# A change to a kernel

A Trainium2 kernel in raw Bass. Each change is traced through the code before it is run; then its result is given, and at the end why.

## The inputs

From the reference program:

~~~python
kernel_name = 'mk_macaron_d2_jaxref_r8_be6ae6'
~~~

The reference program's inputs, by name, type and shape:

~~~text
L0_attn_x: float32 [16, 512, 128]
L0_attn_WQ: float32 [128, 128]
L0_attn_WK: float32 [128, 128]
L0_attn_WV: float32 [128, 128]
L0_ffn_Wg: float32 [128, 8]
L0_ffn_bg: float32 [8]
L0_ffn_W1: float32 [8, 128, 512]
L0_ffn_b1: float32 [8, 512]
L0_ffn_W2: float32 [8, 512, 128]
L0_ffn_b2: float32 [8, 128]
L1_attn_W_in: float32 [512, 128]
L1_attn_conv_w1: float32 [256, 4]
L1_attn_conv_b1: float32 [256]
L1_attn_conv_w2: float32 [256, 4]
L1_attn_conv_b2: float32 [256]
L1_attn_conv_gates: float32 [2]
L1_attn_W_x: float32 [96, 256]
L1_attn_W_dt: float32 [256, 64]
L1_attn_b_dt: float32 [256]
L1_attn_A_log: float32 [256, 16]
L1_attn_D_param: float32 [256]
L1_attn_W_out: float32 [128, 256]
L1_ffn_gate_w: float32 [128, 8]
L1_ffn_w1: float32 [8, 128, 512]
L1_ffn_b1: float32 [8, 512]
L1_ffn_w2: float32 [8, 512, 128]
L1_ffn_b2: float32 [8, 128]
L1_ffn_gamma: float32 [128]
L1_ffn_beta: float32 [128]
~~~

## The kernel

This version passes the check below. Parts that the changes do not touch are left out, as marked.

~~~python
import concourse.bass as bass
from concourse import mybir
from contextlib import ExitStack
F32 = mybir.dt.float32
BF16 = mybir.dt.bfloat16
I32 = mybir.dt.int32
U32 = mybir.dt.uint32
ALU = mybir.AluOpType
ACT = mybir.ActivationFunctionType
AX = mybir.AxisListType
P = 128
BATCH, SEQ, D = 16, 512, 128
TOKENS = BATCH * SEQ
TILES = TOKENS // P
SEQ_TILES = SEQ // P
EXPERTS, TOPK, HIDDEN = 8, 2, 512
FT = HIDDEN // P
BLOCK = 256
BANK = 512
RING = 4
# ... lines 21 to 33 left out
PACK = HIDDEN + FT * D + FT
EPS = 1e-5
NEG = -1e30
SCALE = D ** -0.5
INNER, STATES, RANK, TAPS = 256, 16, 64, 4
DT = INNER // P
PAD = 2 * (TAPS - 1)
class Chain:
    def __init__(self, eng, sem):
        self.eng, self.sem, self.n, self.base = eng, sem, 0, None
    def turn(self, i, per, turns):
        self.base, self.start, self.per, self.turns = i * per, self.n, per, turns
# ... lines 46 to 49 left out
    def __call__(self, ins):
        ins.then_inc(self.sem, 1)
        self.n += 1
        self.eng.wait_ge(self.sem, self.n if self.base is None else self.base + self.n)
class Core:
    pass
class Stage:
    def __init__(self, nc, name):
        self.nc, self.name, self.ctx, self.sems = nc, name, ExitStack(), []
    def sem(self, n):
        self.sems.append(self.nc.alloc_semaphore(f"{self.name}_{n}"))
        return self.sems[-1]
    def sb(self, n, shape, dtype=F32):
        return self.ctx.enter_context(self.nc.sbuf_tensor(f"{self.name}_{n}", shape, dtype))
    def pb(self, n, shape, dtype=F32):
        return self.ctx.enter_context(self.nc.psum_tensor(f"{self.name}_{n}", shape, dtype))
    def block(self):
        return self.ctx.enter_context(self.nc.Block())
    def __enter__(self):
        return self
    def __exit__(self, *error):
        self.ctx.__exit__(*error)
        if error[0] is None:
            self.nc.clear_and_free_semaphores(self.sems)
            self.nc.all_engine_barrier()
# ... lines 75 to 82 stand in the diff
        if chain is not None:
            chain.turn(i, links, turns)
        body(i * 2 + 3, 1, i + 1, False, False)
# ... lines 86 to 92 stand in the diff
        self.asked, self.logged, self.rooted, self.begun = (st.sem(f"{name}_{n}") for n in ("asked", "logged", "rooted", "begun"))
        self.stats = st.sb(f"{name}_stats", [P, tiles, 6])
        self.scaled = st.sem(f"{name}_scaled")
        self.mean, self.odd, self.var, self.shift = (st.sb(f"{name}_{n}", [P, tiles]) for n in ("mean", "odd", "var", "shift"))
        self.shifted, self.root, self.newton, self.rstd = (st.sb(f"{name}_{n}", [P, self.w, tiles]) for n in ("shifted", "root", "newton", "rstd"))
    def dve_stats(self, nc, chain, s):
        chain.eng.sem_inc(self.begun, 1)
        st, m, o, v = self.stats, self.mean, self.odd, self.var
        for j in range(self.tiles):
            last = nc.vector.bn_stats(st[:, j, :], rows_of(self.k.X, s * self.tiles + j))
        chain(last)
        nc.vector.tensor_tensor(m[:, :], st[:, :, 1], st[:, :, 4], ALU.add)
        nc.vector.tensor_tensor(v[:, :], st[:, :, 2], st[:, :, 5], ALU.add)
        chain(nc.vector.tensor_tensor(o[:, :], st[:, :, 1], st[:, :, 4], ALU.subtract))
        nc.vector.tensor_scalar(m[:, :], m[:, :], 0.5, None, ALU.mult)
        chain(nc.vector.scalar_tensor_tensor(out=o[:, :], in0=o[:, :], scalar=0.25, in1=o[:, :], op0=ALU.mult, op1=ALU.mult))
        chain(nc.vector.scalar_tensor_tensor(out=v[:, :], in0=v[:, :], scalar=1.0 / D, in1=o[:, :], op0=ALU.mult, op1=ALU.add))
        last = nc.vector.tensor_scalar(self.shifted[:, 0, :], v[:, :], EPS, None, ALU.add)
        if self.w == 2:
            last = nc.vector.tensor_scalar(self.shifted[:, 1, :], v[:, :], 1.0 + EPS, EPS * EPS, ALU.mult, ALU.add)
        last.then_inc(self.asked, 1)
    def act_root(self, nc, act, s):
        act.wait_ge(self.asked, s + 1)
        nc.scalar.activation(self.root[:, :, :], self.shifted[:, :, :], ACT.Ln).then_inc(self.logged, 1)
        act.wait_ge(self.logged, s + 1)
        nc.scalar.activation(self.root[:, :, :], self.root[:, :, :], ACT.Exp, scale=-0.5).then_inc(self.rooted, 1)
    def dve_finish(self, nc, dve, chain, s):
        dve.wait_ge(self.rooted, s + 1)
        chain(nc.vector.scalar_tensor_tensor(out=self.newton[:, :, :], in0=self.root[:, :, :], scalar=-0.5, in1=self.root[:, :, :], op0=ALU.mult, op1=ALU.mult))
        chain(nc.vector.tensor_tensor(self.newton[:, :, :], self.newton[:, :, :], self.shifted[:, :, :], ALU.mult))
        chain(nc.vector.scalar_tensor_tensor(out=self.rstd[:, :, :], in0=self.newton[:, :, :], scalar=1.5, in1=self.root[:, :, :], op0=ALU.add, op1=ALU.mult))
    def dve_scales(self, nc):
        return nc.vector.scalar_tensor_tensor(out=self.shift[:, :], in0=self.mean[:, :], scalar=-1.0, in1=self.rstd[:, self.w - 1, :], op0=ALU.mult, op1=ALU.mult)
    def act_apply(self, nc, act, out, s):
        act.wait_ge(self.scaled, s + 1)
        for j in range(self.tiles):
            last = nc.scalar.activation(out[:, j, 0:D], rows_of(self.k.X, s * self.tiles + j), ACT.Identity, bias=self.shift[:, j:j + 1], scale=self.rstd[:, self.w - 1, j:j + 1])
        return last
    def dve_apply(self, nc, out, s):
        for j in range(self.tiles):
            last = nc.vector.tensor_scalar(out[:, j, 0:D], rows_of(self.k.X, s * self.tiles + j), self.mean[:, j:j + 1],
                                           self.rstd[:, self.w - 1, j:j + 1], ALU.subtract, ALU.mult)
        return last
class Router:
    def __init__(self, st, k, first, psT, psL, psP, tiles=SEQ_TILES, whole=False):
        self.k, self.first, self.psT, self.psL, self.psP = k, first, psT, psL, psP
        T = self.tiles = tiles
        self.whole, sets = whole, TILES // tiles if whole else 2
        self.copies = TOPK * tiles
        self.norm = Norm(st, k, "r", double=not first, tiles=tiles)
        self.normed, self.flipped, self.turned, self.scored, self.centred = map(st.sem, ("r_normed", "r_flipped", "r_turned", "r_scored", "r_centred"))
        self.exped, self.chosen, self.placed, self.rowed, self.taken = map(st.sem, ("r_exped", "r_chosen", "r_placed", "r_rowed", "r_taken"))
        self.scattered = [st.sem(f"r_scattered{i}") for i in range(1 if whole else 2)]
        self.zeroed, self.tabled = st.sem("r_zeroed"), st.sem("r_tabled")
        self.xn = st.sb("r_xn", [P, sets, T, ROW])
        self.xnT = st.sb("r_xnT", [P, T * P])
        self.L, self.prob, self.work = (st.sb(f"r_{n}", [P, T, EXPERTS]) for n in ("L", "prob", "work"))
        self.top, self.inv = st.sb("r_top", [P, T]), st.sb("r_inv", [P, T])
        self.pv = st.sb("r_pv", [P, 2, T])
        self.hot = st.sb("r_hot", [P, T, TOPK * EXPERTS])
        self.hot_bf = st.sb("r_hot_bf", [P, T, TOPK * EXPERTS], BF16)
        self.pos = st.sb("r_pos", [P, T, TOPK * EXPERTS])
        self.run = st.sb("r_run", [P, TOPK * EXPERTS])
        self.row = st.sb("r_row", [P, T, TOPK])
        self.idx = st.sb("r_idx", [P, sets, T * TOPK], I32)
    def four(self, s):
        return bass.ds(s * self.tiles, self.tiles)
    def free(self, eng, b, turn):
        if not self.whole and not (isinstance(turn, int) and turn == 0):
            eng.wait_ge(self.scattered[b], turn * (self.copies * 16))
# ... lines 163 to 178 stand in the diff
        k, n = self.k, self.norm
        n.dve_finish(nc, dve, chain, s)
        self.free(dve, b, turn)
        nc.vector.tensor_scalar(self.xn[:, b, :, D], k.token[:, self.four(s)], 1.0, None, ALU.mult)
        last = n.dve_apply(nc, self.xn[:, b, :, :], s)
        last.then_inc(self.normed, 1)
        if not self.first:
            chain(nc.vector.scalar_tensor_tensor(out=n.odd[:, :], in0=n.mean[:, :], scalar=-0.5, in1=n.rstd[:, 0, :], op0=ALU.mult, op1=ALU.mult))
            chain(nc.vector.tensor_scalar(n.rstd[:, 0, :], n.rstd[:, 0, :], 0.5, 1.0, ALU.mult, ALU.add))
            for j in range(self.tiles):
                x = rows_of(k.X, s * self.tiles + j)
                last = nc.vector.tensor_scalar(x, x, n.rstd[:, 0, j:j + 1], n.odd[:, j:j + 1], ALU.mult, ALU.add)
            chain(last)
    def pe_1(self, nc, pe, s, b):
        self.pe_1a(nc, pe, s, b)
        self.pe_1b(nc, pe, s, b)
    def pe_1a(self, nc, pe, s, b):
        psT = self.psT(b)
        pe.wait_ge(self.normed, s + 1)
        for j in range(self.tiles):
            last = nc.tensor.transpose(psT[:, j * P:(j + 1) * P], self.xn[:, b, j, 0:D], self.k.ident[:, :])
        last.then_inc(self.flipped, 1)
    def pe_1b(self, nc, pe, s, b):
        psL = self.psL(b)
        pe.wait_ge(self.turned, s + 1)
        for j in range(self.tiles):
            last = nc.tensor.matmul(psL[:, j * EXPERTS:(j + 1) * EXPERTS], self.xnT[:, j * P:(j + 1) * P], self.k.gate_w[:, 0 if self.first else 1, :], start=True, stop=True)
        last.then_inc(self.scored, 1)
    def act_1(self, nc, act, s, b):
        act.wait_ge(self.flipped, s + 1)
        if self.first:
            nc.scalar.activation(self.xnT[:, :], self.psT(b), ACT.Copy).then_inc(self.turned, 1)
        else:
            nc.scalar.activation(self.xnT[:, :], self.psT(b), ACT.Identity, scale=self.k.gamma[:, :], bias=self.k.beta[:, :]).then_inc(self.turned, 1)
# ... lines 213 to 216 left out
    def dve_2a(self, nc, dve, chain, s, b):
        L, src = self.L, self.psL(b)[:, 0:self.tiles * EXPERTS].rearrange("p (t e) -> p t e", t=self.tiles)
        dve.wait_ge(self.scored, s + 1)
        if self.first:
            chain(nc.vector.tensor_tensor(L[:, :, :], src, self.k.bg[:, :].rearrange("p (a e) -> p a e", a=1).to_broadcast([P, self.tiles, EXPERTS]), ALU.add))
            src = L[:, :, :]
        chain(nc.vector.tensor_reduce(self.top[:, :], src, AX.X, ALU.max))
        nc.vector.tensor_tensor(L[:, :, :], src, self.wide(self.top[:, :]), ALU.subtract).then_inc(self.centred, 1)
    def act_2(self, nc, act, s):
        act.wait_ge(self.centred, s + 1)
        nc.scalar.activation(self.prob[:, :, :], self.L[:, :, :], ACT.Exp).then_inc(self.exped, 1)
    def dve_2b(self, nc, dve, chain, s, b):
        k, prob, work, hot = self.k, self.prob, self.work, self.hot[:, :, :]
        rank = k.small[:, 0:EXPERTS].rearrange("p (a e) -> p a e", a=1).to_broadcast([P, self.tiles, EXPERTS])
        dve.wait_ge(self.exped, s + 1)
# ... lines 232 to 245 left out
    def pe_2(self, nc, pe, s, b):
        psP, W, T = self.psP(b), TOPK * EXPERTS, self.tiles
        pe.wait_ge(self.chosen, s + 1)
        for j in range(T + 1):
            for i in range(j):
                last = nc.tensor.matmul(psP[:, j * W:(j + 1) * W], self.k.ones[:, :], self.hot_bf[:, i, :], start=(i == 0), stop=(j == T and i == T - 1))
            if j < T:
                last = nc.tensor.matmul(psP[:, j * W:(j + 1) * W], self.k.before[:, :], self.hot_bf[:, j, :], start=(j == 0), stop=True)
        last.then_inc(self.placed, 1)
    def dve_2c(self, nc, dve, chain, s, b):
        k, W, T = self.k, TOPK * EXPERTS, self.tiles
        psP, pos = self.psP(b), self.pos
        dve.wait_ge(self.placed, s + 1)
        chain(nc.vector.tensor_tensor(pos[:, :, :], psP[:, 0:T * W].rearrange("p (t c) -> p t c", t=T), self.all4(self.run[:, :]), ALU.add))
        nc.vector.tensor_tensor(self.run[:, :], psP[:, T * W:(T + 1) * W], self.run[:, :], ALU.add)
        chain(nc.vector.tensor_tensor(pos[:, :, :], pos[:, :, :], self.hot[:, :, :], ALU.mult))
        chain(nc.vector.tensor_reduce(self.row[:, :, :], pos[:, :, :].rearrange("p t (c e) -> p t c e", c=TOPK), AX.X, ALU.add))
        nc.vector.tensor_copy(self.idx[:, b, :], self.row[:, :, :].rearrange("p t c -> p (t c)")).then_inc(self.rowed, 1)
# ... lines 264 to 270 stand in the diff
        self.last_row = pool.to_reg(DUMP - 1)
    def pool(self, pool, s, b):
        for i in range(self.copies):
            self.pool_one(pool, s, b, i)
    def pool_one(self, pool, s, b, i):
        if i == 0:
            pool.wait_ge(self.rowed, s + 1)
            pool.sem_inc(self.taken, 1)
        pool.indirect_dma_start(out=self.k.xslots[:, :], out_offset=bass.IndirectOffsetOnAxis(ap=self.idx[:, b, i:i + 1].bitcast(U32), axis=0),
                                in_=self.xn[:, b, i // 2, :], in_offset=None, bounds_check=self.last_row, oob_is_err=False).then_inc(self.scattered[0 if self.whole else b], 16)
    def dve_tables(self, nc, dve, chain, st):
        k, E = self.k, EXPERTS
        names = "n1 start length nblk end before ones".split()
        n1, start, length, nblk, end, before, ones = (st.sb(f"r_{n}", [P, E]) for n in names)
        count_i = st.sb("r_count_i", [P, E], I32)
        owner, late = (st.sb(f"r_{n}", [P, NBLK, E]) for n in ("owner", "late"))
# ... lines 287 to 346 left out
class Take:
    def __init__(self, st, k, source, tiles=SEQ_TILES):
        self.k, self.tiles, self.source = k, tiles, source
        self.arrived = [st.sem(f"t_arrived{i}") for i in range(2)]
        self.taken, self.summed = st.sem("t_taken"), st.sem("t_summed")
        self.rows = st.sb("t_rows", [P, 2, tiles, TOPK * D])
    def load(self, eng, s):
        n = TOPK * self.tiles * P
        if s >= 2:
            eng.wait_ge(self.taken, s - 1)
        rows = self.source[s * n:(s + 1) * n, :].rearrange("(t p c) d -> p t (c d)", p=P, c=TOPK)
        eng.dma_start(self.rows[:, s % 2, :, :], rows).then_inc(self.arrived[s % 2], 16)
    def pe(self, nc, pe, s, b, turn, out):
# ... lines 360 to 364 left out
        last.then_inc(self.summed, 1)
    def dve_sum(self, nc, dve, s, total):
        x = self.k.X[:, bass.ds(s * self.tiles, self.tiles), :]
        dve.wait_ge(self.summed, s + 1)
        nc.vector.tensor_tensor(x, x, total, ALU.add).then_inc(self.taken, 1)
        dve.wait_ge(self.taken, s + 1)
    def dve(self, nc, dve, chain, s, b, turn):
        x = self.k.X[:, bass.ds(s * self.tiles, self.tiles), :]
        dve.wait_ge(self.arrived[b], turn * 16 + 16)
        for c in range(TOPK):
            chain(nc.vector.tensor_tensor(x, x, self.rows[:, b, :, c * D:(c + 1) * D], ALU.add))
        dve.sem_inc(self.taken, 1)
def plain_stage(nc, k, name, source, route, out=None, blank=()):
    routing = route is not None
    tiles = 2 * SEQ_TILES if routing else SEQ_TILES
    steps = TILES // tiles
    with Stage(nc, name) as st:
        gather = source is not None
        G = Take(st, k, source, tiles) if gather else None
        blanked = st.sem("blanked")
        linked, cleared, added = st.sem("linked"), st.sem("cleared"), st.sem("added")
        if routing:
            psT, psL, psP = st.pb("psT", [P, tiles * P]), st.pb("psL", [P, 2, BANK]), st.pb("psP", [P, BANK])
# ... lines 388 to 390 left out
            nothing = st.sb("nothing", [P, BLOCK])
        saved = st.sem("saved")
        block = st.block()
        def order(eng, head, tail, chain=None, links=0):
# ... lines 395 to 404 left out
        def _(dve):
# ... lines 406 to 411 left out
            def head(s, b, turn):
                if gather:
# ... lines 414 to 417 left out
                    if not routing:
                        dve.sem_inc(added, 1)
# ... lines 420 to 422 left out
            def tail(s, b):
# ... lines 424 to 427 left out
            links = (2 if gather else 0) + (sum(R.links()) + 4 if routing else 0)
# ... lines 429 to 431 left out
        if routing:
            @block.scalar
            def _(act):
# ... lines 435 to 444 left out
            def _(pe):
                order(pe, lambda s, b, turn: R.pe_1(nc, pe, s, b), lambda s, b: R.pe_2(nc, pe, s, b))
        if routing:
            @block.gpsimd
            def _(pool):
# ... lines 450 to 453 left out
        def _(sp):
# ... lines 455 to 459 left out
        if out is not None:
            @block.scalar
            def _(act):
                for s in range(BATCH):
                    act.wait_ge(added, s + 1)
                    act.dma_start(out[s * SEQ:(s + 1) * SEQ, :].rearrange("(t p) d -> p t d", p=P), k.X[:, s * 4:s * 4 + 4, :]).then_inc(saved, 16)
                act.wait_ge(saved, BATCH * 16)
def load_stage(nc, k, x, consts, l0_bg, gate_w, gamma, beta):
    with Stage(nc, "load") as st:
# ... lines 469 to 475 left out
        def _(pool):
# ... lines 477 to 479 left out
        def _(sp):
# ... lines 481 to 488 left out
        def _(act):
# ... lines 490 to 493 left out
        def _(dve):
# ... lines 495 to 503 left out
def blocks_stage(nc, k, name, pack, down_bias, gelu, target, affine=False):
    with Stage(nc, name) as st:
        sem, sb, pb = st.sem, st.sb, st.pb
# ... lines 507 to 511 left out
        W = sb("W", [P, RING, PACK])
# ... lines 513 to 524 left out
        def turns(eng, one):
# ... lines 526 to 534 left out
        def _(sp):
            def load(j, q, waits):
# ... lines 537 to 544 left out
                sp.dma_start(W[:, q, :], pack[bass.ds(e, 1), :, :].rearrange("a p n -> (a p) n")).then_inc(w_ready[q], 16)
# ... lines 546 to 552 left out
        def _(pool):
            last_row = pool.to_reg(NOWHERE - 1)
            def one(j, q, t):
                pool.wait_ge(y_ready, j + 1)
                pool.sem_inc(sent, 1)
# ... lines 558 to 564 left out
        def _(pe):
# ... lines 566 to 570 left out
            def one(j, q, t):
# ... lines 572 to 574 left out
                for f in range(FT):
                    nc.tensor.matmul(psH[:, f, 0:BLOCK], W[:, q, f * P:(f + 1) * P], xT[:, b, :], start=True, stop=True).then_inc(h_summed, 1)
# ... lines 577 to 589 left out
        def _(act):
            with act.Fori(0, TURNS) as t:
                for q in range(RING):
                    b = q % 2
                    for f in range(FT):
                        act.wait_ge(h_summed, (t * RING + q) * FT + f + 1)
                        nc.scalar.activation(H[:, b, f, :], psH[:, f, 0:BLOCK], gelu, bias=W[:, q, HIDDEN + FT * D + f:HIDDEN + FT * D + f + 1]).then_inc(h_ready, 1)
        @block.vector
        def _(dve):
# ... lines 599 to 626 left out
            meant(0, 0, 0)
            turns(dve, one)
def attention_stage(nc, k, wqkv, source):
    with Stage(nc, "att") as st:
        sem, sb, pb = st.sem, st.sb, st.pb
        w_ready, linked, normed, flipped, turned, q_summed, k_summed, v_summed, qk_ready, v_ready = map(
            sem, ("w_ready", "linked", "normed", "flipped", "turned", "q_summed", "k_summed", "v_summed", "qk_ready", "v_ready"))
        scored, topped, exped, p_flipped, p_turned, summed, added, holed, cleared = map(
            sem, ("scored", "topped", "exped", "p_flipped", "p_turned", "summed", "added", "holed", "cleared"))
        W = sb("W", [P, 3, P])
        xn = sb("xn", [P, 4, D])
        xnT = sb("xnT", [P, SEQ])
# ... lines 639 to 651 stand in the diff
        R = Router(st, k, True, lambda b: psT[:, :], lambda b: psR[:, 0:4 * EXPERTS], lambda b: psR[:, 256:])
        block = st.block()
        ST = SEQ_TILES
        @block.sync
        def _(sp):
            sp.dma_start(W[:, :, :], wqkv).then_inc(w_ready, 16)
# ... lines 658 to 818 stand in the diff
            R.dve_tables(nc, dve, chain, st)
CONV_STEPS = {1: ((0, (0, 1)),), 2: ((0, (2, 3)),), 3: ((1, (0, 1, 2)),), 4: ((1, (3,)), (2, (0, 1))), 5: ((2, (2, 3)), (3, (0,))),
              6: ((3, (1, 2, 3)),), 7: ((4, (0,)), (5, (0,)))}
EMPTY_STEPS = {2: (0,), 4: (1,), 5: (2,), 7: (3,), 8: (4, 5)}
def scan_stage(nc, k, w, source):
    with Stage(nc, "ssm") as st:
        sem, sb, pb = st.sem, st.sb, st.pb
        Win = sb("Win", [P, 2 * INNER])
        Wtap = sb("Wtap", [P, 2, TAPS, INNER])
        Wx = sb("Wx", [P, DT, RANK + 2 * STATES])
        Wdt = sb("Wdt", [RANK, INNER])
        Wout = sb("Wout", [P, DT, D])
# ... lines 831 to 833 left out
        xn = sb("xn", [P, 4, D])
# ... lines 835 to 843 left out
        ST, NB = SEQ_TILES, STATES
# ... lines 845 to 852 left out
        G, N = Take(st, k, source), Norm(st, k, "n")
        R = Router(st, k, False, lambda b: psR[:, :], lambda b: psR[:, 0:4 * EXPERTS], lambda b: psR[:, 256:])
        psR4 = psR[:, :].rearrange("p (a d) -> p a d", a=ST)
        (loaded, linked, loose, exp_ready, setup, normed, flipped, turned, fronted, emptied, silu_done, halved, mixed, projected, low_ready, one_ready, dt_summed, v_ready,
         abs_ready, u_ready, l_ready, delta_ready, ux_ready) = map(sem, "loaded linked loose exp_ready setup normed flipped turned fronted emptied silu_done halved mixed projected low_ready one_ready dt_summed v_ready abs_ready u_ready l_ready delta_ready ux_ready".split())
        dA_ready, dBx_done, h_ready, hc_ready, y_summed, y_ready, out_summed, added, cleared, z_done = map(
            sem, "dA_ready dBx_done h_ready hc_ready y_summed y_ready out_summed added cleared z_done".split())
        block = st.block()
        positive = lambda count: not isinstance(count, int) or count > 0
        there = lambda s, d: not isinstance(s, int) or 0 <= s + d < BATCH
        def run(eng, main, between, chain=None, links=0):
            turns = (BATCH - 6) // 2
            def body(s, b, turn):
                for n in range(NB):
                    main(s, b, n)
                    between(s, b, turn, n)
# ... lines 869 to 880 left out
        def _(sp):
# ... lines 882 to 886 left out
            def spread(s, b):
# ... lines 888 to 891 left out
                for c in range(CHUNKS):
                    if s > 0 or c >= SLOTS:
                        sp.wait_ge(hc_ready, s * NB + (c - SLOTS + 1) * CHUNK)
                    sp.dma_start(BC[:, c % SLOTS, :, :, :], both[:, :, c * CHUNK:(c + 1) * CHUNK, :].to_broadcast([P, 2, CHUNK, SEQ])).then_inc(bc_ready[c % SLOTS], 16)
# ... lines 896 to 903 left out
        def _(pe):
            def flip(s):
                pe.wait_ge(normed, s + 1)
                if positive(s):
                    pe.wait_ge(v_ready, s)
# ... lines 909 to 929 left out
            def project(s, b):
                pe.wait_ge(emptied, s * 6 + 6)
                pe.wait_ge(mixed, s + 1)
                for dt in range(DT):
                    last = nc.tensor.matmul(psA[0:RANK + 2 * STATES, 0, :], Wx[:, dt, :], xc[:, b, dt, :], start=(dt == 0), stop=(dt == DT - 1))
                last.then_inc(projected, 1)
            def steps(s):
# ... lines 937 to 946 left out
            def total(s, b, n):
# ... lines 948 to 962 left out
            def between(s, b, turn, n):
                if there(s, -1):
                    if n == 2:
                        out(s - 1)
                    if n == 7:
                        if there(s, 2):
                            pe.wait_ge(G.taken, s + 3)
# ... lines 970 to 981 left out
                if there(s, 2):
                    if n == 4:
                        if there(s, -1):
                            pe.wait_ge(added, s)
# ... lines 986 to 1005 left out
        def _(act):
            def to_hT(s):
                act.wait_ge(flipped, s + 1)
                nc.scalar.activation(hT[:, PAD:], psA[:, 1, :], ACT.Copy).then_inc(turned, 1)
            def empty(s, b, g):
                c, dt = g // 2, g % 2
                act.wait_ge(fronted, s * 6 + g + 1)
                if g < 4:
                    nc.scalar.activation(pre[:, g, :], psA[:, g % 2, :], ACT.Identity, bias=col[:, dt, c:c + 1]).then_inc(emptied, 1)
                else:
                    nc.scalar.activation(zs[:, b, dt, :], psA[:, g % 2, :], ACT.Copy).then_inc(emptied, 1)
            def silu(s, b):
# ... lines 1018 to 1023 left out
                nc.scalar.activation(xc[:, b, :, :], pre[:, 0:DT, :], ACT.Identity, scale=gates[:, 0:1]).then_inc(halved, 1)
            def to_low(s):
# ... lines 1026 to 1028 left out
                nc.scalar.activation(low[:, :], psA[0:RANK + 2 * STATES, 0, :], ACT.Copy).then_inc(low_ready, 1)
            def soften(s):
# ... lines 1031 to 1036 left out
                last.then_inc(v_ready, 1)
                act.wait_ge(abs_ready, s + 1)
                nc.scalar.activation(soft, absv, ACT.Exp, scale=-1.0).then_inc(u_ready, 1)
                act.wait_ge(u_ready, s + 1)
                nc.scalar.activation(rest[:, :, :], soft, ACT.Identity, bias=1.0).then_inc(one_ready, 1)
                act.preload_act_table_set("natural_log")
                nc.scalar.activation(absv, soft, ACT.Ln, bias=1.0).then_inc(l_ready, 1)
# ... lines 1044 to 1057 left out
            def between(s, b, turn, n):
# ... lines 1059 to 1080 left out
                if there(s, 2):
                    if n == 11:
                        N.act_apply(nc, act, xn, s + 2).then_inc(normed, 1)
            act.wait_ge(loaded, 7 * 16)
            nc.scalar.activation(A[:, :, :], col[:, :, 4:], ACT.Exp).then_inc(exp_ready, 1)
            act.wait_ge(loose, 2)
            nc.scalar.activation(gates[:, :], gates[:, :], ACT.Exp).then_inc(exp_ready, 1)
            act.wait_ge(setup, 1)
            N.act_root(nc, act, 0)
            N.act_apply(nc, act, xn, 0).then_inc(normed, 1)
# ... lines 1091 to 1097 left out
            N.act_apply(nc, act, xn, 1).then_inc(normed, 1)
# ... lines 1099 to 1105 left out
        def _(pool):
            def main(s, b, n):
# ... lines 1108 to 1112 left out
                nc.gpsimd.tensor_tensor(HC[:, n % RP, :, :], H[:, n % RH, :, :], BC[:, n // CHUNK % SLOTS, 1, n % CHUNK:n % CHUNK + 1, :].to_broadcast([P, DT, SEQ]), ALU.mult).then_inc(hc_ready, 1)
# ... lines 1114 to 1121 left out
        def _(dve):
            chain = Chain(dve, linked)
            def stats(s, b, turn):
                G.dve_sum(nc, dve, s, psR4)
                N.dve_stats(nc, chain, s)
            def normalize(s):
                N.dve_finish(nc, dve, chain, s)
                N.dve_scales(nc).then_inc(N.scaled, 1)
# ... lines 1130 to 1146 left out
            def add(s):
                dve.wait_ge(out_summed, s + 1)
                four = k.X[:, bass.ds(s * ST, ST), :]
                nc.vector.tensor_tensor(four, four, psR[:, :].rearrange("p (a d) -> p a d", a=ST), ALU.add).then_inc(added, 1)
            def main(s, b, n):
# ... lines 1152 to 1156 left out
                odd = n % 2
# ... lines 1158 to 1221 left out
            links = 4 + 3 + 4 + sum(R.links_0()) + 2
# ... lines 1223 to 1237 left out
        sb = lambda n, s, t=F32: ctx.enter_context(nc.sbuf_tensor(n, s, t))
        k.X = sb("X", [P, TILES, D])
        k.ident = sb("ident", [P, P])
        k.ident_bf = sb("ident_bf", [P, P], BF16)
        k.before = sb("before", [P, P], BF16)
        k.causal = sb("causal", [P, P], BF16)
# ... lines 1244 to 1311 left out
~~~

## The check

Each version is built for the chip and then run in the instruction-level simulator with its race detector on. The run must end, and the outputs must be finite and agree with the reference within bounds. A version can fail by a data race, a semaphore race, a deadlock, NaN or inf, wrong values, a read of memory that it has not written, or a refusal by the build. The simulator fills memory that was never written with NaN and refuses most reads of bytes that still belong to an earlier tile. The race detector takes semaphore waits and drains, with what follows from them, as order. Queue order serves between TensorE's matmuls and transposes, except in the row-tile case below; on another engine it does not order a compute instruction's write after an earlier compute instruction's read, whatever the distance. It also counts as data races, when nothing orders them, two engines on one PSUM bank and 32-partition quadrant, reads included; two matmuls from different row tiles of one tiling mode into one bank and quadrant; and two Pool instructions in which different Q7 cores both read or both write the same 16 partitions, the cores being counted from each operand's start partition. A wait on an engine's compute instruction covers its earlier compute instructions. Most reads of SBUF or PSUM bytes last written under another tensor's name are refused, padding included.

## Change 1, to the kernel above

~~~diff
--- before.py
+++ after.py
@@ -75,8 +75,8 @@
 def rows_of(x, t, n=1):
     v = x[:, bass.ds(t, n), :]
     return v.rearrange("p a d -> p (a d)") if n == 1 else v
-def sequences(eng, body, chain=None, links=0, steps=BATCH):
-    turns = (steps - 4) // 2
+def sequences(eng, body, chain=None, links=0, steps=BATCH, tail=1):
+    turns = (steps - 3 - tail) // 2
     for s in range(3):
         body(s, s % 2, s // 2, s == 0, False)
     with eng.Fori(0, turns) as i:
@@ -86,7 +86,8 @@
         body(i * 2 + 4, 0, i + 2, False, False)
         if chain is not None:
             chain.leave()
-    body(steps - 1, 1, steps // 2 - 1, False, True)
+    for s in range(steps - tail, steps):
+        body(s, s % 2, s // 2, False, s == steps - 1)
 class Norm:
     def __init__(self, st, k, name, double=False, tiles=SEQ_TILES):
         self.k, self.w, self.tiles = k, 2 if double else 1, tiles
@@ -163,16 +164,18 @@
     def dve_0(self, nc, dve, chain, s, b, turn):
         k, n = self.k, self.norm
         n.dve_finish(nc, dve, chain, s)
-        n.dve_scales(nc)
-        chain(nc.vector.scalar_tensor_tensor(out=n.odd[:, :], in0=n.mean[:, :], scalar=-0.5, in1=n.rstd[:, 0, :], op0=ALU.mult, op1=ALU.mult))
-        nc.vector.tensor_scalar(n.rstd[:, 0, :], n.rstd[:, 0, :], 0.5, 1.0, ALU.mult, ALU.add).then_inc(n.scaled, 1)
+        last = n.dve_scales(nc)
+        if not self.first:
+            chain(nc.vector.scalar_tensor_tensor(out=n.odd[:, :], in0=n.mean[:, :], scalar=-0.5, in1=n.rstd[:, 0, :], op0=ALU.mult, op1=ALU.mult))
+            last = nc.vector.tensor_scalar(n.rstd[:, 0, :], n.rstd[:, 0, :], 0.5, 1.0, ALU.mult, ALU.add)
+        last.then_inc(n.scaled, 1)
         self.free(dve, b, turn)
         nc.vector.tensor_scalar(self.xn[:, b, :, D], k.token[:, self.four(s)], 1.0, None, ALU.mult)
     def act_0(self, nc, act, s, b, turn):
         n = self.norm
         self.free(act, b, turn)
         n.act_apply(nc, act, self.xn[:, b, :, :], s).then_inc(self.normed, 1)
-        for j in range(self.tiles):
+        for j in range(0 if self.first else self.tiles):
             x = rows_of(self.k.X, s * self.tiles + j)
             nc.scalar.activation(x, x, ACT.Identity, bias=n.odd[:, j:j + 1], scale=n.rstd[:, 0, j:j + 1])
     def dve_1(self, nc, dve, chain, s, b, turn):
@@ -264,7 +267,7 @@
     def dve_start(self, nc):
         return nc.vector.tensor_copy(self.run[:, :], self.k.small[:, BASE:BASE + TOPK * EXPERTS])
     def links_0(self):
-        return (3 + 1,) + self.links()[1:]
+        return (3 if self.first else 3 + 1,) + self.links()[1:]
     def links(self):
         return (3, 2, 11 + 2, 3) if self.first else (3 + 3, 1, 11 + 2, 3)
     def pool_start(self, pool):
@@ -639,13 +642,11 @@
         QT, KT = sb("QT", [P, 2, SEQ]), sb("KT", [P, 2, SEQ])
         V = sb("V", [P, 2, 4, D])
         hole, S, E, PT = (sb(n, [P, 2, SEQ]) for n in ("hole", "S", "E", "PT"))
-        top, ntop, total, inv = (sb(n, [P, 2]) for n in ("top", "ntop", "total", "inv"))
+        top, ntop, total, inv = (sb(n, [P, SEQ_TILES]) for n in ("top", "ntop", "total", "inv"))
         empty = sb("empty", [P, SPREAD * ROW])
         psT = pb("psT", [P, SEQ])
-        psQ, psK = pb("psQ", [P, SEQ]), pb("psK", [P, SEQ])
-        psS = pb("psS", [P, 2, SEQ])
-        psE = pb("psE", [P, SEQ])
-        psO = pb("psO", [P, D])
+        psQ, psO = pb("psQ", [P, SEQ]), pb("psO", [P, D])
+        psS, psE = pb("psS", [P, 2, SEQ]), pb("psE", [P, 2, SEQ])
         psR = pb("psR", [P, SEQ])
         G = Take(st, k, source)
         N = Norm(st, k, "n")
@@ -658,161 +659,229 @@
             for s in range(BATCH):
                 G.load(sp, s)
             R.sp_pads(nc, sp, empty[:, :], cleared)
+        there = lambda s, d: not isinstance(s, int) or 0 <= s + d < BATCH
+        positive = lambda count: not isinstance(count, int) or count > 0
         @block.gpsimd
         def _(pool):
             R.pool_start(pool)
             def body(s, b, turn, first, last):
-                if not first:
-                    R.pool(pool, s - 1, 1 - b)
-            sequences(pool, body)
+                if there(s, -2):
+                    R.pool(pool, s - 2, b)
+            sequences(pool, body, tail=3)
+            R.pool(pool, BATCH - 2, 0)
             R.pool(pool, BATCH - 1, 1)
         @block.tensor
         def _(pe):
             pe.wait_ge(w_ready, 16)
-            def project(s):
+            def project_a(s):
                 pe.wait_ge(normed, s + 1)
                 for j in range(ST):
                     ins = nc.tensor.transpose(psT[:, j * P:(j + 1) * P], xn[:, j, :], k.ident[:, :])
                 ins.then_inc(flipped, 1)
+            def project_b(s):
                 pe.wait_ge(turned, s + 1)
                 nc.tensor.matmul(psQ[:, :], W[:, 0, :], xnT[:, :], start=True, stop=True).then_inc(q_summed, 1)
-                nc.tensor.matmul(psK[:, :], W[:, 1, :], xnT[:, :], start=True, stop=True).then_inc(k_summed, 1)
+                nc.tensor.matmul(psT[:, :], W[:, 1, :], xnT[:, :], start=True, stop=True).then_inc(k_summed, 1)
+                pe.wait_ge(qk_ready, s * 2 + 1)
                 for j in range(ST):
-                    ins = nc.tensor.matmul(psT[:, j * P:(j + 1) * P], xnT[:, j * P:(j + 1) * P], W[:, 2, :], start=True, stop=True)
+                    ins = nc.tensor.matmul(psQ[:, j * P:(j + 1) * P], xnT[:, j * P:(j + 1) * P], W[:, 2, :], start=True, stop=True)
                 ins.then_inc(v_summed, 1)
+            def scores(s, b, i):
+                t, h, n = s * ST + i, i % 2, (i + 1) * P
+                if i == 0:
+                    pe.wait_ge(qk_ready, s * 2 + 2)
+                if positive(t - 1):
+                    pe.wait_ge(topped, t - 1)
+                if i > 0:
+                    nc.tensor.matmul(psS[:, h, 0:i * P], QT[:, b, i * P:n], KT[:, b, 0:i * P], start=True, stop=True)
+                nc.tensor.matmul(psS[:, h, i * P:n], QT[:, b, i * P:n], KT[:, b, i * P:n], start=True, stop=False)
+                nc.tensor.matmul(psS[:, h, i * P:n], k.ident_bf[:, :], k.causal[:, :], start=False, stop=True).then_inc(scored, 1)
+            def flip_p(s, i):
+                pe.wait_ge(exped, s * ST + i + 1)
+                for j in range(i + 1):
+                    ins = nc.tensor.transpose(psE[:, i % 2, j * P:(j + 1) * P], E[:, i % 2, j * P:(j + 1) * P], k.ident[:, :])
+                ins.then_inc(p_flipped, 1)
+            def weigh(s, b, i):
+                t = s * ST + i
+                pe.wait_ge(p_turned, t + 1)
+                if i == 0:
+                    pe.wait_ge(v_ready, s + 1)
+                if positive(t):
+                    pe.wait_ge(added, t)
+                for j in range(i + 1):
+                    ins = nc.tensor.matmul(psO[:, :], PT[:, i % 2, j * P:(j + 1) * P], V[:, b, j, :], start=(j == 0), stop=(j == i))
+                ins.then_inc(summed, 1)
             def body(s, b, turn, first, last):
-                def scores(i):
-                    n = (i + 1) * P
-                    if i > 0:
-                        nc.tensor.matmul(psS[:, i % 2, 0:i * P], QT[:, b, i * P:n], KT[:, b, 0:i * P], start=True, stop=True)
-                    nc.tensor.matmul(psS[:, i % 2, i * P:n], QT[:, b, i * P:n], KT[:, b, i * P:n], start=True, stop=False)
-                    nc.tensor.matmul(psS[:, i % 2, i * P:n], k.ident_bf[:, :], k.causal[:, :], start=False, stop=True).then_inc(scored, 1)
-                pe.wait_ge(qk_ready, s * 2 + 2)
-                scores(0)
                 for i in range(ST):
                     if i + 1 < ST:
-                        scores(i + 1)
-                    pe.wait_ge(exped, s * ST + i + 1)
-                    for j in range(i + 1):
-                        ins = nc.tensor.transpose(psE[:, j * P:(j + 1) * P], E[:, i % 2, j * P:(j + 1) * P], k.ident[:, :])
-                    ins.then_inc(p_flipped, 1)
-                    pe.wait_ge(p_turned, s * ST + i + 1)
-                    if i == 0:
-                        pe.wait_ge(v_ready, s + 1)
-                    if not (i == 0 and first):
-                        pe.wait_ge(added, s * ST + i)
-                    for j in range(i + 1):
-                        ins = nc.tensor.matmul(psO[:, :], PT[:, i % 2, j * P:(j + 1) * P], V[:, b, j, :], start=(j == 0), stop=(j == i))
-                    ins.then_inc(summed, 1)
-                    if i == 1 and not first:
+                        scores(s, b, i + 1)
+                    elif there(s, 1):
+                        scores(s + 1, 1 - b, 0)
+                    if i > 0:
+                        flip_p(s, i - 1)
+                    elif there(s, -1):
+                        flip_p(s - 1, ST - 1)
+                    if i >= 2:
+                        weigh(s, b, i - 2)
+                    elif there(s, -1):
+                        weigh(s - 1, 1 - b, i + 2)
+                    if i == 0 and there(s, -2):
+                        R.pe_1b(nc, pe, s - 2, b)
+                    if i == 1 and there(s, 1):
+                        project_a(s + 1)
+                    if i == 2:
+                        if there(s, -2):
+                            R.pe_2(nc, pe, s - 2, b)
+                        if there(s, 1):
+                            project_b(s + 1)
+                    if i == 3 and there(s, -1):
+                        if there(s, 1):
+                            pe.wait_ge(v_ready, s + 2)
                         R.pe_1a(nc, pe, s - 1, 1 - b)
-                    if i == 2 and not first:
-                        R.pe_1b(nc, pe, s - 1, 1 - b)
-                    if i == 2 and not last:
-                        project(s + 1)
-                    if i == 3 and not first:
-                        R.pe_2(nc, pe, s - 1, 1 - b)
-            project(0)
-            sequences(pe, body)
-            R.pe_1(nc, pe, BATCH - 1, 1)
-            R.pe_2(nc, pe, BATCH - 1, 1)
+            project_a(0)
+            project_b(0)
+            scores(0, 0, 0)
+            sequences(pe, body, tail=3)
+            s, b = BATCH - 1, 1
+            flip_p(s, 3)
+            R.pe_1b(nc, pe, s - 1, 0)
+            weigh(s, b, 2)
+            weigh(s, b, 3)
+            R.pe_2(nc, pe, s - 1, 0)
+            R.pe_1(nc, pe, s, b)
+            R.pe_2(nc, pe, s, b)
         @block.scalar
         def _(act):
             act.preload_act_table_set("natural_log_exp_and_others")
-            def turn(s):
+            def normal(s):
+                N.act_apply(nc, act, xn, s).then_inc(normed, 1)
+            def turn_rows(s):
                 act.wait_ge(flipped, s + 1)
                 nc.scalar.activation(xnT[:, :], psT[:, :], ACT.Copy).then_inc(turned, 1)
             def projections(s, b):
                 act.wait_ge(q_summed, s + 1)
                 nc.scalar.activation(QT[:, b, :], psQ[:, :], ACT.Copy).then_inc(qk_ready, 1)
                 act.wait_ge(k_summed, s + 1)
-                nc.scalar.activation(KT[:, b, :], psK[:, :], ACT.Copy).then_inc(qk_ready, 1)
+                nc.scalar.activation(KT[:, b, :], psT[:, :], ACT.Copy).then_inc(qk_ready, 1)
                 act.wait_ge(v_summed, s + 1)
-                nc.scalar.activation(V[:, b, :, :], psT[:, :].rearrange("p (a d) -> p a d", a=4), ACT.Copy).then_inc(v_ready, 1)
-            def body(s, b, _, first, last):
+                nc.scalar.activation(V[:, b, :, :], psQ[:, :].rearrange("p (a d) -> p a d", a=4), ACT.Copy).then_inc(v_ready, 1)
+            def turn_p(s, i):
+                t, n = s * ST + i, (i + 1) * P
+                act.wait_ge(p_flipped, t + 1)
+                if positive(t - 1):
+                    act.wait_ge(summed, t - 1)
+                nc.scalar.activation(PT[:, i % 2, 0:n], psE[:, i % 2, 0:n], ACT.Copy).then_inc(p_turned, 1)
+            def body(s, b, turn, first, last):
                 for i in range(ST):
-                    n = (i + 1) * P
-                    act.wait_ge(topped, s * ST + i + 1)
-                    nc.scalar.activation(E[:, i % 2, 0:n], S[:, i % 2, 0:n], ACT.Exp, bias=ntop[:, i % 2:i % 2 + 1], scale=SCALE,
-                                         accum_out=total[:, i % 2:i % 2 + 1]).then_inc(exped, 1)
+                    t, n = s * ST + i, (i + 1) * P
+                    act.wait_ge(topped, t + 1)
+                    if positive(t - 1):
+                        act.wait_ge(p_flipped, t - 1)
+                    nc.scalar.activation(E[:, i % 2, 0:n], S[:, i % 2, 0:n], ACT.Exp, bias=ntop[:, i:i + 1], scale=SCALE,
+                                         accum_out=total[:, i:i + 1]).then_inc(exped, 1)
+                    if i > 0:
+                        turn_p(s, i - 1)
+                    elif there(s, -1):
+                        turn_p(s - 1, ST - 1)
+                    if i == 0:
+                        if there(s, 1):
+                            normal(s + 1)
+                        if there(s, -2):
+                            R.act_2(nc, act, s - 2)
+                    if i == 1:
+                        if there(s, 1):
+                            turn_rows(s + 1)
+                        if there(s, -1):
+                            R.norm.act_root(nc, act, s - 1)
+                    if i == 2:
+                        if there(s, -1):
+                            R.act_0(nc, act, s - 1, 1 - b, turn - 1 + b)
+                        if there(s, 1):
+                            projections(s + 1, 1 - b)
                     if i == 3:
-                        if not first:
-                            R.act_2(nc, act, s - 1)
-                        if not last:
-                            projections(s + 1, 1 - b)
-                    act.wait_ge(p_flipped, s * ST + i + 1)
-                    nc.scalar.activation(PT[:, i % 2, 0:n], psE[:, 0:n], ACT.Copy).then_inc(p_turned, 1)
-                    if i == 0 and not first:
-                        R.norm.act_root(nc, act, s - 1)
-                    if i == 1:
-                        if not last:
-                            N.act_root(nc, act, s + 1)
-                        if not first:
+                        if there(s, 2):
+                            N.act_root(nc, act, s + 2)
+                        if there(s, -1):
                             R.act_1(nc, act, s - 1, 1 - b)
-                    if i == 2 and not last:
-                        turn(s + 1)
             N.act_root(nc, act, 0)
-            turn(0)
+            normal(0)
+            turn_rows(0)
             projections(0, 0)
-            sequences(act, body)
-            R.norm.act_root(nc, act, BATCH - 1)
-            R.act_1(nc, act, BATCH - 1, 1)
-            R.act_2(nc, act, BATCH - 1)
+            N.act_root(nc, act, 1)
+            sequences(act, body, tail=3)
+            s, b = BATCH - 1, 1
+            turn_p(s, 3)
+            R.act_2(nc, act, s - 1)
+            R.norm.act_root(nc, act, s)
+            R.act_0(nc, act, s, b, s // 2)
+            R.act_1(nc, act, s, b)
+            R.act_2(nc, act, s)
         @block.vector
         def _(dve):
             chain = Chain(dve, linked)
             clear_rows(nc, empty[:, :]).then_inc(cleared, 1)
             chain(R.dve_start(nc))
-            G.dve(nc, dve, chain, 0, 0, 0)
-            N.dve_stats(nc, chain, 0)
-            N.dve_finish(nc, dve, chain, 0)
-            N.dve_apply(nc, xn, 0).then_inc(normed, 1)
+            def stats(s, b, turn):
+                G.dve(nc, dve, chain, s, b, turn)
+                N.dve_stats(nc, chain, s)
+            def normalize(s):
+                N.dve_finish(nc, dve, chain, s)
+                N.dve_scales(nc).then_inc(N.scaled, 1)
+            def mask(s, i):
+                t, n, h = s * ST + i, (i + 1) * P, i % 2
+                dve.wait_ge(scored, t + 1)
+                chain(nc.vector.tensor_scalar(hole[:, h, 0:n], psS[:, h, 0:n], 0.0, NEG, ALU.is_equal, ALU.mult))
+                if positive(t - 1):
+                    dve.wait_ge(exped, t - 1)
+                dve.sem_inc(holed, 1)
+                chain(nc.vector.tensor_tensor_reduce(out=S[:, h, 0:n], in0=psS[:, h, 0:n], in1=hole[:, h, 0:n], scale=1.0, scalar=3.0 * NEG,
+                                                     op0=ALU.add, op1=ALU.max, accum_out=top[:, i:i + 1]))
+                nc.vector.tensor_scalar(ntop[:, i:i + 1], top[:, i:i + 1], -SCALE, None, ALU.mult).then_inc(topped, 1)
+            def finish(s, i):
+                t = s * ST + i
+                dve.wait_ge(exped, t + 1)
+                chain(nc.vector.reciprocal(inv[:, i:i + 1], total[:, i:i + 1]))
+                dve.wait_ge(summed, t + 1)
+                nc.vector.scalar_tensor_tensor(out=rows_of(k.X, t), in0=psO[:, :], scalar=inv[:, i:i + 1], in1=rows_of(k.X, t),
+                                               op0=ALU.mult, op1=ALU.add).then_inc(added, 1)
+            stats(0, 0, 0)
+            normalize(0)
+            stats(1, 1, 0)
             def body(s, b, turn, first, last):
-                def mask(i):
-                    n, h = (i + 1) * P, i % 2
-                    dve.wait_ge(scored, s * ST + i + 1)
-                    chain(nc.vector.tensor_scalar(hole[:, h, 0:n], psS[:, h, 0:n], 0.0, NEG, ALU.is_equal, ALU.mult))
-                    dve.sem_inc(holed, 1)
-                    chain(nc.vector.tensor_tensor_reduce(out=S[:, h, 0:n], in0=psS[:, h, 0:n], in1=hole[:, h, 0:n], scale=1.0, scalar=3.0 * NEG,
-                                                         op0=ALU.add, op1=ALU.max, accum_out=top[:, h:h + 1]))
-                    nc.vector.tensor_scalar(ntop[:, h:h + 1], top[:, h:h + 1], -SCALE, None, ALU.mult).then_inc(topped, 1)
-                def finish(i):
-                    t, h = s * ST + i, i % 2
-                    dve.wait_ge(exped, s * ST + i + 1)
-                    chain(nc.vector.reciprocal(inv[:, h:h + 1], total[:, h:h + 1]))
-                    dve.wait_ge(summed, s * ST + i + 1)
-                    nc.vector.scalar_tensor_tensor(out=rows_of(k.X, t), in0=psO[:, :], scalar=inv[:, h:h + 1], in1=rows_of(k.X, t),
-                                                   op0=ALU.mult, op1=ALU.add).then_inc(added, 1)
-                mask(0)
-                if not first:
+                mask(s, 0)
+                if there(s, 1):
+                    normalize(s + 1)
+                if there(s, -1):
+                    finish(s - 1, 2)
+                if there(s, -2):
+                    R.dve_2a(nc, dve, chain, s - 2, b)
+                mask(s, 1)
+                if there(s, -1):
+                    finish(s - 1, 3)
                     dve.wait_ge(added, s * ST)
                     R.norm.dve_stats(nc, chain, s - 1)
-                mask(1)
-                if not last:
-                    G.dve(nc, dve, chain, s + 1, 1 - b, turn + b)
-                    N.dve_stats(nc, chain, s + 1)
-                finish(0)
-                if not first:
-                    R.dve_1(nc, dve, chain, s - 1, 1 - b, turn - 1 + b)
-                mask(2)
-                if not last:
-                    N.dve_finish(nc, dve, chain, s + 1)
-                    N.dve_apply(nc, xn, s + 1).then_inc(normed, 1)
-                finish(1)
-                if not first:
-                    R.dve_2a(nc, dve, chain, s - 1, 1 - b)
-                mask(3)
-                finish(2)
-                if not first:
-                    R.dve_2b(nc, dve, chain, s - 1, 1 - b)
-                finish(3)
-                if not first:
-                    R.dve_2c(nc, dve, chain, s - 1, 1 - b)
-            sequences(dve, body, chain, 2 * (3 * ST + 2 + 4 + 3 + 4 + sum(R.links())))
+                if there(s, -2):
+                    R.dve_2b(nc, dve, chain, s - 2, b)
+                mask(s, 2)
+                finish(s, 0)
+                if there(s, -1):
+                    R.dve_0(nc, dve, chain, s - 1, 1 - b, turn - 1 + b)
+                if there(s, -2):
+                    R.dve_2c(nc, dve, chain, s - 2, b)
+                mask(s, 3)
+                finish(s, 1)
+                if there(s, 2):
+                    stats(s + 2, b, turn + 1)
+            sequences(dve, body, chain, 2 * (3 * ST + 2 + 4 + 3 + 4 + sum(R.links_0())), tail=3)
             s, b = BATCH - 1, 1
+            finish(s, 2)
+            R.dve_2a(nc, dve, chain, s - 1, 0)
+            finish(s, 3)
             dve.wait_ge(added, BATCH * ST)
             R.norm.dve_stats(nc, chain, s)
-            R.dve_1(nc, dve, chain, s, b, s // 2)
+            R.dve_2b(nc, dve, chain, s - 1, 0)
+            R.dve_0(nc, dve, chain, s, b, s // 2)
+            R.dve_2c(nc, dve, chain, s - 1, 0)
             R.dve_2a(nc, dve, chain, s, b)
             R.dve_2b(nc, dve, chain, s, b)
             R.dve_2c(nc, dve, chain, s, b)
~~~

### Trace

1. Hunks in order.
- `sequences` gains `tail`; `turns = (steps - 3 - tail) // 2`; the tail is unrolled.
- `dve_0` and `act_0` drop the X rescale when `first`; `links_0` starts with 3.
- `top, ntop, total, inv` become `[P, 4]`; `psK` goes; `psE` gets two banks.
- Pool scatters sequence s-2.
- PE: K goes to `psT`, V to `psQ`; scores, flips and weighs are skewed.
- ACT takes over both normalizations.
- DVE is reordered, with new links.

2. Loop counts. `tail=3` gives turns 5: s = 0..2 unrolled, 3..12 looped, 13..15 unrolled. For looped s, s-2 and s+2 lie in 1..14, so `there` being true is right. With `tail=1`, turns is 6 and the last call is `body(15, 1, 7, False, True)`, as before.

3. PSUM. `psT` 1, `psQ` 1, `psO` 1, `psS` 2, `psE` 2, `psR` 1: eight banks, which fits.

4. Chain links per body. Masks give 4×2 and finishes 4×1, so 12 = 3·ST. `G.dve` gives 2, `N.dve_stats` 4, `N.dve_finish` 3, `R.norm.dve_stats` 4. `dve_0` with `first` gives 3, matching `links_0`. `dve_2a` gives 2 and `dve_2c` 3. `dve_2b` is left out, and its 13 is unchanged. The count agrees.

5. Turn values. `stats(s + 2, b, turn + 1)` passes (s+2)//2. `turn - 1 + b` for s-1: s=1 gives 0, s=2 gives 0, s=4 gives 1, each (s-1)//2. `free` in body s waits on the scatter of s-3, which needs `dve_2c(s-3)` from body s-1. No cycle arises.

6. `psT` users. In PE body s: `project_a(s+1)` at i=1, K at i=2, `pe_1a(s-1)` at i=3.
- K overwrites after `turned >= s+2`, so `turn_rows` has finished.
- `pe_1a` follows `v_ready >= s+2`, which covers the earlier `KT` copy on ACT. At s=15 no projection exists, and `v_ready >= 16` was waited in body 14.
- `project_a(s+1)` against `act_1(s-2)`: `pe_1b(s-2)` at i=0 waits the router's `turned >= s-1`. At s=0, `scores(0,0,0)` waited `qk_ready >= 2`. At s=1, `weigh(0,0,0)` waited `v_ready >= 1`, but the K(1) copy needs `qk_ready >= 4`, which `scores(1,1,0)` waited in body 0. All covered.

7. `psQ`. The V matmuls wait `qk_ready >= 2s+1`, the Q copy. Q(s+1) against the V(s) copy: `turned >= s+2` comes from a later ACT instruction, which covers it.

8. `psS` and `psE`. `scores(t)` waits `topped >= t-1`, so `mask(t-2)` has left the bank. `flip_p(t)` waits `exped >= t+1`. ACT step u issues exp(u), then `turn_p(u-1)`, so `turn_p(t-2)` precedes exp(t) and is covered. `turn_p(t)` waits `summed >= t-1` for `PT`, and exp(t) waits `p_flipped >= t-1` for `E`.

9. Small tiles. exp(t) writes `total[:, i]`, last read by `finish(t-4)`. DVE order in body s is mask0, finish(s-1,2), mask1, finish(s-1,3), mask2, finish0, mask3, finish1, so `finish(t-4)` precedes `mask(t-1)`, and `topped >= t+1` covers it. `mask(t)` waits `exped >= t-1` before writing `S` and `ntop`. `inv[:, i]` is rewritten after chain waits on later DVE instructions. `weigh(t)` waits `added >= t` for `psO`.

10. `QT`, `KT`, `V` slots. `projections(s+1, 1-b)` overwrites the slot of s-1. Its last reader, `weigh(s-1, 3)`, issues at PE i=1, ahead of the Q matmul whose `q_summed` ACT waits on.

11. Norm `N`. `normal(s+1)` reads `N.shift`, `N.rstd` and X and writes `xn`.
- `xn` against `project_a(s)`: ACT waited `flipped >= s+1` one body earlier.
- `normalize(s+2)` waits `rooted >= s+3`, from `act_root(s+2)`, which follows `normal(s+1)` on ACT. For `normalize(1)`, `act_root(1)` follows `normal(0)`.
- `dve_stats(s+2)` rewrites `mean` after chains that cover `dve_scales(s+1)`.
- `act_root(s+2)` writes `root` after `asked`, issued later than `dve_finish(s+1)`.
- `finish(s, 0)` writes X rows that `normal(s)` read; it waits `exped >= 4s+1`, a later ACT instruction for every s including 0.

12. Router norm. `dve_0(s-1)` waits `rooted >= s`, from `R.norm.act_root(s-1)` at ACT i=1 of body s, which follows `act_0(s-2)` of body s-1. `shift` and `rstd` are safe. The epilogue keeps this order.

13. The token column. `dve_0` increments `scaled` and afterwards writes `xn[:, b, :, D]` with no increment. ACT writes only `0:D`. Pool reads the whole row after `rowed`, a later DVE instruction, which covers the write. `self.free(dve, ...)` orders it after the earlier scatter.

14. `idx`. `dve_2c(s-2, b)` writes `idx[:, b]`, last read by the scatter of s-4. `dve_0(s-2)` in body s-1 called `free` with turn (s-2)//2, covering that scatter. In the epilogue `dve_2c(14)` relies on `dve_0(14)` from body 15, likewise.

15. `psR`, one bank holding `psL` and `psP`. In body s PE writes `pe_1b(s-2)` at i=0 and `pe_2(s-2)` at i=2; DVE reads in `dve_2a(s-2)` and `dve_2c(s-2)`.
- `pe_2` waits `chosen`, from `dve_2b`, after `dve_2a`.
- `pe_1b(s-2)` against `dve_2c(s-3)`, issued in DVE body s-1 between `finish(s-1,0)` and `mask(s-1,3)`. At PE i=0, `flip_p(s-1, 3)` waits `exped >= 4s`; that exp waited `topped >= 4s` from `mask(s-1,3)`. Covered transitively.
- Epilogue `pe_1b(14)` follows `flip_p(15, 3)`, which follows `mask(15,3)`, after `dve_2c(13)`.

16. Epilogue `pe_1b(15)` against `dve_2c(14)`. PE runs `pe_2(14)`, then `pe_1a(15)` waiting `normed >= 16`, then `pe_1b(15)` waiting `turned >= 16`. `normed` comes from `act_0(15)`, which waits `scaled >= 16` and `free`. DVE order is `dve_2b(14)`, `dve_0(15)`, `dve_2c(14)`, so `scaled` fires before `dve_2c(14)`. `free(act, 1, 7)` waits on `scattered[1]`, the scatter of 13. Pool issues that after `rowed >= 14`, from `dve_2c(13)` only. `act_1(15)` waits only `flipped`. `added >= 63` in `weigh(15, 3)` comes from `finish(15, 2)`, earlier still. No wait links `dve_2c(14)`, which reads `psR[:, 256:]`, to the matmuls writing `psR[:, 0:32]`. Both span 128 partitions of one bank. The Trainium skill, page "PSUM — Partial Sum Buffer", states that two engines on one bank and quadrant collide even on disjoint columns. The old kernel had `dve_2c(14)` ahead of `dve_1(15)`, whose `normed` supplied the order.

17. Remaining places. The router `xnT` write in `act_1(15)` follows `flipped >= 16`, after `pe_1b(14)`. `prob` is guarded by `centred`. Deadlock check in body s: `dve_2b(s-2)` needs `act_2` at ACT i=0, which needs `dve_2a`, `pe_1b` at PE i=0 and `finish(s-1,2)`; `weigh(s-1,2)` needs `turn_p(s-1,2)` from the previous body. `normal(s+1)` needs only `normalize` after mask0. At i=2, `act_0` needs `dve_0`, after `finish(s,0)`, whose `weigh` needs only ACT i=1; `projections` needs `project_b`, after `pe_2`, which needs only `chosen`. No cycle appears.

18. Weighing. Space, link counts, turns and the steady-state buffers close on printed waits. The one open pair is in the epilogue: TensorE writing `psL(15)` and VectorE reading `psP(14)` in the `psR` bank with no semaphore path between them. That gap exists on every schedule, and nothing traced fails before it. The forecast is a PSUM bank data race.

Verdict before the run: it fails with a data race (chance of passing: 17 in 100).

### Result

The version failed with a data race.

~~~text
PsumBankConflict: PSUM bank conflict (core 0): PE WRITE(att_psR) and the earlier DVE READ(att_psR) both use PSUM bank 7, partitions 0-31, and nothing orders them: the earlier instruction is DVE instruction #2232 and engine PE is only synchronized with DVE instructions through #2229.
Prior Instruction I-5940 : DVE TensorTensor wait:S[att_linked]>=717 out=[dt.float32@att_r_run_set:[[16, 128], [1, 16]]] in=[dt.float32@att_psR_set+320:[[512, 128], [1, 16]], dt.float32@att_r_run_set:[[16, 128], [1, 16]]] op=AluOpType.add 
Current Instruction I-3750 :  PE Matmult wait:S[att_r_turned]>=16 out=[dt.float32@att_psR_set:[[512, 128], [1, 8]]] in=[dt.float32@gate_w_set:[[16, 128], [1, 8]], dt.float32@att_r_xnT_set:[[512, 128], [1, 128]]] start_tensor_calc=True stop_tensor_calc=True tile_size=(128, 128) tile_position=(0, 0) 
~~~

## Trying a fix

Step 16 found it: I-5940, DVE #2232, is the `run` addition in `dve_2c(14)`; I-3750 is `pe_1b(15)`, synchronized only through #2229, both on bank 7. A repair must put `dve_2c(14)` before the `scaled` increment of `dve_0(15)`, which already leads to `turned >= 16`.

~~~diff
--- before.py
+++ after.py
@@ -881,6 +881,6 @@
             R.norm.dve_stats(nc, chain, s)
             R.dve_2b(nc, dve, chain, s - 1, 0)
+            R.dve_2c(nc, dve, chain, s - 1, 0)
             R.dve_0(nc, dve, chain, s, b, s // 2)
-            R.dve_2c(nc, dve, chain, s - 1, 0)
             R.dve_2a(nc, dve, chain, s, b)
             R.dve_2b(nc, dve, chain, s, b)
~~~

`scaled >= 16` now follows both PSUM reads of `dve_2c(14)`, and `act_0(15)`, `normed` and `pe_1a(15)` carry that order to `pe_1b(15)`. `pe_2(14)` precedes `pe_1(15)` on TensorE and needs only `chosen`, so no cycle arises. Increment counts and space stay the same, and the epilogue lies outside the loop. The remaining risk is a later race that this failure hid, or one in left-out lines. Chance of passing: 88 in 100.

The patched version passed the check.

The run confirms that the swap closes the reported race and that no second fault appears in the simulator; the patched version was not run on a chip. The patch cures the fault. It gives up the overlap of `act_0(15)` and `pe_1a(15)` with `dve_2c(14)`. "A repair must put" is too strong: a TensorE wait for `rowed >= 15` ahead of `R.pe_1(nc, pe, s, b)` would also supply the order.

## Why change 1 failed

The rule, from the check and the Trainium skill's "PSUM — Partial Sum Buffer" alike: two engines on one bank and quadrant need ordering, even on disjoint columns. In the original kernel `dve_2c(14)` closed body 15, ahead of `dve_1(15)`, whose `normed` carried the order.

On a chip an overlap raises `PSUM_COLLISION` and can corrupt the read feeding `run` and `pos`; whether timing produces the overlap is not run.

The trace in hindsight. Step 16 decided it, by the real cause; `normed >= 16`, `turned >= 16`, `rowed >= 14` and `added >= 63` recount correctly.

Step 17 is false in "whose `weigh` needs only ACT i=1": `weigh(s, b, 0)` also waits `v_ready >= s + 1` and, for s > 0, `added >= 4s`. Both are raised earlier, so no cycle follows.

Steps 4 and 15 rested on the left-out lines of `dve_2b` (its 13 links, the `chosen` increment), so step 18 is false in saying that the link counts and the steady-state buffers "close on printed waits". The patched version changes only the order of two calls in the DVE epilogue, so its pass settles for the simulator the link count, the deadlock question of the loop body and the steady-state pairs.

To carry over. When pipeline stages are re-skewed and the epilogue is rewritten by hand, list again every writer and reader of a shared PSUM bank for the last trips, and follow each semaphore chain back to the instruction that increments it. An order that the loop body gets through other waits can be missing there.
